# A change to a kernel

A Trainium2 kernel in raw Bass. Each change is traced through the code before it is run; then its result is given, and at the end why.

## The inputs

From the reference program:

~~~python
kernel_name = 'mk_prb_d1_jaxref_r4_513f70'
~~~

The reference program's inputs, by name, type and shape:

~~~text
L0_attn_x: float32 [1, 2048, 512]
L0_attn_slope_rate: float32 [16, 1, 1]
L0_attn_W_qkvu: float32 [2048, 512]
L0_attn_W_out: float32 [512, 512]
L0_ffn_w_router: float32 [512]
L0_ffn_wq: float32 [512, 2048]
L0_ffn_bq: float32 [2048]
L0_ffn_wk: float32 [512, 1024]
L0_ffn_bk: float32 [1024]
L0_ffn_wv: float32 [512, 1024]
L0_ffn_bv: float32 [1024]
L0_ffn_wo: float32 [2048, 512]
L0_ffn_w_gate: float32 [512, 2048]
L0_ffn_w_up: float32 [512, 2048]
L0_ffn_w_down: float32 [2048, 512]
L0_ffn_ln1_w: float32 [512]
L0_ffn_ln2_w: float32 [512]
~~~

## The kernel

This version passes the check below. Parts that the changes do not touch are left out, as marked.

~~~python
import math
import concourse.bass as bass
from concourse import mybir
from contextlib import ExitStack
P = 128
N_TOK, DM = 2048, 512
NH, DH = 16, 32
NK = DM // P
GROUP = 256
G = N_TOK // GROUP
CH = GROUP // P
N_TILES = N_TOK // P
SEL = N_TOK // 8
NS = SEL // P
FH, FKV, FD = 16, 8, 128
# ... lines 16 to 22 stand in the diff
    f32, f32r, bf16, i32 = mybir.dt.float32, mybir.dt.float32r, mybir.dt.bfloat16, mybir.dt.int32
    ALU, ACT = mybir.AluOpType, mybir.ActivationFunctionType
    V, S, T, Q = nc.vector, nc.scalar, nc.tensor, nc.gpsimd
    x_t = x.rearrange("(n p) d -> n p d", p=P)
# ... lines 27 to 33 left out
    with ctx:
        start_of_sbuf, end_of_sbuf = nc.sbuf_base + 31 & ~31, nc.sbuf_usable_end
        def at(name, kb, shape, dt=f32):
            offset = start_of_sbuf + int(kb * KB)
            size = math.prod(shape[1:]) * (2 if dt == bf16 else 4)
            assert offset + size <= end_of_sbuf, name
            return nc.alloc_sbuf_tensor_at(name, shape, dt, offset=offset)
        W_SPLIT = {q: tuple(at(f"W{q}{part}", 16 * n + 8 * i, [P, NK, DM], f32r) for i, part in enumerate("hl"))
                   for n, q in enumerate("KQVU")}
        raw = [at(f"raw{i}", kb, [P, 4, DM]) for i, kb in enumerate((124, 0, 8))]
        whi = [at(f"whi{i}", 16 + 16 * i, [P, 4, DM], f32r) for i in range(3)]
        wlo = [at(f"wlo{i}", 24 + 16 * i, [P, 4, DM], f32r) for i in range(3)]
        xTh, xTl = (at(n, kb, [P, 2, NK, GROUP], f32r) for n, kb in (("xTh", 64), ("xTl", 72)))
        KR = at("KR", 64, [P, FKV, SEL])
        x1, delta = (at(n, kb, [P, NS, DM]) for n, kb in (("x1", 64), ("delta", 68)))
        KT, QT, VT, UT = ([at(f"{n}{p}", 80 + 16 * p + 4 * i, [P, CH, DM] if n == "VT" else [P, NK, GROUP]) for p in range(2)]
                          for i, n in enumerate(("KT", "QT", "VT", "UT")))
        raw_w = {q: at(f"raw_{q}", kb, [P, NK, DM]) for q, kb in (("K", 80), ("V", 88), ("Q", 96), ("U", 104))}
        staged = at("staged", 80, [P, 2, 2 * SEL])
        rope1, rope2 = (at(n, kb, [P, 2, SEL]) for n, kb in (("rope1", 88), ("rope2", 90)))
        QR = [at(f"QR{i}", kb, [P, 4, SEL]) for i, kb in enumerate((112, 158, 96, 104))]
# ... lines 55 to 61 stand in the diff
        ties = at("ties", 128, [P, N_TOK], bf16)
        XA = at("XA", 132, [P, 2, NK, P])
        MR = at("MR", 154, [P, 2, 2 * P])
        hs = at("hs", 132, [P, NS, DM])
        marks = [at(f"marks{i}", 136 + 4 * i, [P, N_TOK], bf16) for i in range(2)]
        lag, ahead = (at(n, kb, [P, P]) for n, kb in (("lag", 136), ("ahead", 136.5)))
        score_rows = at("score_rows", 136, [N_TILES, P])
        dump = at("dump", 140, [P, DM])
        xsn = at("xsn", 136, [P, NS, DM])
        tab = at("tab", 140, [P, NS * 2 * FD])
        XR = [at(f"XR{i}", kb, [P, DM]) for i, kb in enumerate((140, 142, 190))]
        HTh, HTl = (at(n, kb, [P, NK, SEL], f32r) for n, kb in (("HTh", 144), ("HTl", 148)))
        CS = at("CS", 152, [P, 2, SEL])
        raw_out = at("raw_out", 144, [P, NK, DM])
        uoh, uol = ([at(f"{n}{i}", kb, [P, NK, P], f32r) for i, kb in enumerate(homes)]
                    for n, homes in (("uoh", (154, 132, 186)), ("uol", (156, 134, 188))))
        DEC, A = (at(n, kb, [P, NH, P]) for n, kb in (("DEC", 158), ("A", 166)))
        QD, KD = at("QD", 174, [P, NK, P]), at("KD", 176, [P, DM])
        qdec, sq = (at(n, kb, [P, NK, P]) for n, kb in (("qdec", 178), ("sq", 180)))
        state, state_dec = (at(n, kb, [P, NK, DH]) for n, kb in (("state", 184), ("state_dec", 186)))
        kdec = at("kdec", 182, [P, DM])
        uo = at("uo", 190, [P, 2, NK, P])
        park_l, park_h = (at(n, kb, [P, 2, NK, P], f32r) for n, kb in (("park_l", 190), ("park_h", 116)))
        sq_sum = at("sq_sum", 194.5, [P, P])
        SM, PR, PN = (at(n, kb, [P, 2, 3 * P]) for n, kb in (("SM", 166), ("PR", 169), ("PN", 172)))
        PT = at("PT", 175, [P, 2, 3 * P])
        OTh, OTl = (at(n, kb, [P, 2, SEL], f32r) for n, kb in (("OTh", 181), ("OTl", 183)))
        ao, sg = at("ao", 166, [P, NS, DM]), at("sg", 170, [P, 2, 2 * SEL])
        Woh, Wol = (at(n, kb, [P, NK, DM], f32r) for n, kb in (("Woh", 196), ("Wol", 204)))
        wr_b = at("wr_b", 214, [P, DM])
        ident = at("ident", 216, [P, P])
        below, above, ones_sq = (at(n, 216.5 + 0.25 * i, [P, P], bf16)
                                      for i, n in enumerate(("below", "above", "ones_sq")))
# ... lines 95 to 97 left out
        stats = at("stats", 220.875, [P, NX, 6])
# ... lines 99 to 101 left out
        bqkv = at("bqkv", 221.09375, [P, 2 * FKV + FH])
# ... lines 103 to 110 left out
        mv, var_eps, gain, shift, ms_all, r_all = col(2 * N_TILES), *(col(N_TILES) for _ in range(5))
        mv = mv.rearrange("p (n t) -> p n t", t=2)
        rstd = mv[:, :, 1]
# ... lines 114 to 116 left out
        score_all, n_ge, n_gt, n_eq, rank, chosen, place, before = (col(N_TILES) for _ in range(8))
# ... lines 118 to 120 left out
        def wide(w):
            return lambda i: w.rearrange("(k p) n -> p k n", p=P)[:, :, i * DM:(i + 1) * DM]
# ... lines 123 to 126 left out
        order = ["K0", "V0", "Q0", "V1", "Q1", "K1", "Q2", "O0", "Q3", "O1", "O2", "O3",
                 "G0", "U0", "G1", "U1", "D0", "G2", "U2", "D1", "G3", "U3", "D2", "D3"]
        block_of = {k: n for n, k in enumerate(order)}
# ... lines 130 to 134 left out
        unit_of_step = {1: 8, 2: 9, 3: 10, 4: 11, 5: 12, 6: 13, 8: 14, 9: 15}
        PT_AT, PV_AT, WO_AT = 2, 3, 4
        STEPS = FH + WO_AT
        late_outs = (13, 14, 15)
        out_steps = [0, 1, 2, 3, 4, 5, 7, 8, 10, 11, 12, 13, 14]
        out_at = {h: n for n, h in enumerate(out_steps)}
        bank_jobs = [("unit", u) for u in range(in_chunks)]
        for h in range(STEPS):
            bank_jobs += [("unit", unit_of_step[h])] if h in unit_of_step else []
# ... lines 144 to 147 left out
        def unit_needed(h):
            kv = h // (FH // FKV)
# ... lines 150 to 156 left out
        def value_bias(h):
            return bqkv[:, FKV + FH + h // (FH // FKV):FKV + FH + h // (FH // FKV) + 1]
# ... lines 159 to 163 left out
        load_at = {0: "Q3", 1: "O1", 3: "O2", 5: "O3", 7: "G0", 9: "U0", 10: "G1", 13: "U1", 19: "D0"}
        def ln_tiles(N):
            return [M for M in (2 * N + 7, 2 * N + 8) if NXN <= M < N_TILES]
        RANK, CHOOSE, INDEX, HIDDEN = 6, 10, 11, 12
        def ranked(N, position):
            return 4 * (N - RANK) + position if RANK <= N < RANK + N_TILES // 4 else None
        psum = ctx.enter_context(nc.psum_tensor("banks", [P, 8, 512], f32))
        B = [psum[:, n, :] for n in (0, 7, 1, 2, 4, 3, 6, 5)]
        sums = psum[:, 4:8, 0:P]
# ... lines 173 to 179 stand in the diff
            return (h % 4 + h // 4) % 4
        def by_row(h):
# ... lines 182 to 188 left out
        def chunk(tiles, N):
            return tiles[N // CH % 2][:, :, N % CH * P:(N % CH + 1) * P]
        def sems(names):
            return [ctx.enter_context(nc.semaphore(n)) for n in names.split()]
        class Chain:
            def __init__(self, eng, done):
                self.eng, self.done, self.n = eng, done, 0
            def link(self, ins):
# ... lines 197 to 204 stand in the diff
        part_in, out_w_in = sems("part_in out_w_in")
        w_raw_k, w_raw_q = sems("w_k_0 w_k_1 w_k_2 w_k_3"), sems("w_q_0 w_q_1 w_q_2 w_q_3")
        w_raw = dict(zip("VU", sems("w_raw_v w_raw_u")))
        picked, scattered = sems("picked scattered")
        consts, iota_ok, masks_ok, tok_ok, lag_ok = sems("consts iota_ok masks_ok tok_ok lag_ok")
        decays_ok, dec_ok, causal_ok = sems("decays_ok dec_ok causal_ok")
        k_w_hi, k_w_lo, q_w_hi, q_w_lo, v_w_hi, v_w_lo = sems("k_w_hi k_w_lo q_w_hi q_w_lo v_w_hi v_w_lo")
        u_w_hi, u_w_lo, o_w_hi, o_w_lo = sems("u_w_hi u_w_lo o_w_hi o_w_lo")
        var_ok, rstd_ok, xn_ok, score_ok, gains_ok = sems("var_ok rstd_ok xn_ok score_ok gains_ok")
        xt_ps, xt_hi, xt_lo, proj_ps, proj_sb = sems("xt_ps xt_hi xt_lo proj_ps proj_sb")
        q_dec, kt_ps, k_dec = sems("q_dec kt_ps k_dec")
        s_ps, masked, inter_ps, kv_ps, pv_ps = sems("s_ps masked inter_ps kv_ps pv_ps")
        state_dk, state_ok, uo_ok, sq_ok, sum_sq, rms_ps, ms_ok, r_ok = sems(
            "state_dk state_ok uo_ok sq_ok sum_sq rms_ps ms_ok r_ok")
        uo_hi, uo_lo, out_ps, base_ok, final_ok = sems("uo_hi uo_lo out_ps base_ok final_ok")
        turned_ps, turned_ok, compared, tied, counted = sems("turned_ps turned_ok compared tied counted")
        rank_ok, cnt_ps, oh_ok, idx_ps, idx_ok, pick_read = sems("rank_ok cnt_ps oh_ok idx_ps idx_ok pick_read")
        dve_chain, pool_chain, state_zero = sems("dve_chain pool_chain state_zero")
        fw_hi, fw_lo = sems("fw_hi fw_lo")
        var_s_ok, r_s_ok, hs_ok, ht_ps, tab_ps = sems("var_s_ok r_s_ok hs_ok ht_ps tab_ps")
        cs_ok, ht_hi, ht_lo, sel_ok = sems("cs_ok ht_hi ht_lo sel_ok")
        unit_ps, unit_b, rope_ok, value_ok = sems("unit_ps unit_b rope_ok value_ok")
        sc_ps, sm_ok, exp_ok, pn_ok, pt_ps, pt_ok = sems("sc_ps sm_ok exp_ok pn_ok pt_ps pt_ok")
        sum_ok, ot_ps, ot_hi, ot_lo, wo_ps = sems("sum_ok ot_ps ot_hi ot_lo wo_ps")
        gate_exp, gate_ok = sems("gate_exp gate_ok")
        ao_ok, g_ps, u_ps, sg_ok, mt_ok, mt_hi, mt_lo = sems("ao_ok g_ps u_ps sg_ok mt_ok mt_hi mt_lo")
        down_ps, delta_ok = sems("down_ps delta_ok")
        def last_use(b):
            if b < 3:
                return proj_ps, NPROJ * (G - 1) + 2 * (b + 2)
            k, i = order[b - 3][0], int(order[b - 3][1])
# ... lines 236 to 239 left out
        def proj_tiles(N):
            group = N // CH + 1
            return [NPROJ * group + PER_SLOT * (N % CH) + i for i in range(PER_SLOT)] if group < G else []
        def unit_at(N, position):
            return 4 * (N - (N_TILES - CH)) + position if N >= N_TILES - CH else None
        slots_of_chunks = range(-CH, N_TILES)
        block = ctx.enter_context(nc.Block())
        @block.sync
        def _(sp):
# ... lines 249 to 266 stand in the diff
                for part, src in enumerate((park_h, park_l)):
                    sp.dma_start(uo_all[N, part], src[:, N % 2].bitcast(f32).rearrange("p k m -> p (k m)"))\
                        .then_inc(uo_out[N % 2], 16)
            def load_uo(N):
# ... lines 271 to 274 left out
                elif N == 2:
                    sp.wait_ge(state_ok, N_TILES - 1)
                else:
                    sp.wait_ge(out_ps, N - NUO + 1)
                sp.wait_ge(uo_out[N % 2], 32 * (N // 2 + 1))
                for part, dst in enumerate((uoh, uol)):
                    sp.dma_start(dst[N % NUO][:].bitcast(f32).rearrange("p k m -> p (k m)"), uo_all[N, part])\
                        .then_inc(ur_in[N % NUO], 16)
            def load_x_again(N):
                if N < 2:
                    sp.wait_ge(tab_ps, 1)
                elif N < NXR:
                    for c in range(2):
                        sp.wait_ge(uo_out[c], 32 * N_TILES // 2)
                else:
                    sp.wait_ge(stored[N % NXR], 16 * (N // NXR))
                sp.dma_start(XR[N % NXR][:], x_t[N]).then_inc(xr_in[N % NXR], 16)
            def store(N):
                sp.wait_ge(final_ok, N + 1)
                sp.dma_start(out_t[N], XR[N % NXR][:]).then_inc(stored[N % NXR], 16)
            def load_block(b):
                k = order[b]
# ... lines 297 to 303 left out
            load_x(0)
            sp.dma_start(shead, s_head.partition_broadcast(P)).then_inc(shead_in, 16)
            load_x(1)
            sp.dma_start(shid, s_hid).then_inc(shid_in, 16)
            for k in range(NK):
                sp.dma_start(raw_w["K"][:, k, :], WT_v[:, k, DM:2 * DM]).then_inc(w_raw_k[k], 16)
            load_x(2)
            for k in range(NK):
                sp.dma_start(raw_w["Q"][:, k, :], WT_v[:, k, 0:DM]).then_inc(w_raw_q[k], 16)
            load_x(3)
            sp.dma_start(raw_w["V"][:], WT_v[:, :, 2 * DM:3 * DM]).then_inc(w_raw["V"], 16)
            sp.dma_start(wr_b[:], w_router.partition_broadcast(P)).then_inc(wr_in, 16)
            sp.dma_start(raw_w["U"][:], WT_v[:, :, 3 * DM:4 * DM]).then_inc(w_raw["U"], 16)
            load_x(4)
# ... lines 318 to 330 stand in the diff
                if NXN < N + XT_AHEAD + 1 < N_TILES:
                    load_turned(N + XT_AHEAD + 1)
                if N == RANK - 1:
# ... lines 334 to 336 left out
                    for s in range(NXN):
                        sp.wait_ge(xn_out[s], 16 * (N_TILES // NXN))
                    sp.dma_start(s_bc[:], scores.partition_broadcast(P)).then_inc(sbc_in, 16)
                if N == RANK + 2:
                    for dst, src in ((bqkv[:, 0:FKV], bk), (bqkv[:, FKV:FKV + FH], bq), (bqkv[:, FKV + FH:], bv),
# ... lines 342 to 363 left out
            for h in range(STEPS):
                if h in out_at:
                    n = out_at[h]
                    load_uo(n + NUO)
# ... lines 368 to 371 left out
                if h in load_at:
                    load_block(block_of[load_at[h]])
            for b in range(block_of["D0"] + 1, len(order)):
                load_block(b)
                if b == block_of["D0"] + 1:
                    for N in late_outs:
                        store(N)
            for c in range(NXR):
                sp.wait_ge(stored[c], 16 * len(range(c, N_TILES, NXR)))
        @block.scalar
        def _(act):
# ... lines 383 to 393 left out
            def xt_high(M):
                if M < NXN:
                    act.wait_ge(xt_ps, M + 1)
                    src = tiles4(xt_bank(M)[:])
                else:
                    act.wait_ge(xt_ok, M - NXN + 1)
                    src = XA[:, M % 2]
                act.wait_ge(proj_ps, NPROJ * max(M // CH - 1, 0))
                S.activation(xTh[:, M // CH % 2, :, M % CH * P:(M % CH + 1) * P], src, ACT.Copy).then_inc(xt_hi, 1)
            def evacuate(tile):
# ... lines 404 to 406 left out
                if j == 0:
                    used = CH * max(g - 1, 0)
                    if name == "K":
                        act.wait_ge(q_w_lo if g else k_w_lo, NK), act.wait_ge(s_ps, used), act.wait_ge(kt_ps, used)
                    if name == "Q":
                        act.wait_ge(q_w_lo, NK), act.wait_ge(s_ps, used), act.wait_ge(q_dec, used)
# ... lines 413 to 426 left out
            def mean_square(N):
                act.wait_ge(rms_ps, N + 1)
                S.activation(ms_all[:, N:N + 1], rms_bank(N)[:, 0:1], ACT.Identity, bias=eps_rms).then_inc(ms_ok, 1)
# ... lines 430 to 441 left out
            def block_hi(b):
                act.wait_ge(raw_in[b % 3], 16 * (b // 3 + 1))
                act.wait_ge(*last_use(b))
                S.activation(halves(b)[0][:], raw[b % 3][:], ACT.Copy).then_inc(fw_hi, 1)
# ... lines 446 to 481 left out
            for N in slots_of_chunks:
                tiles = proj_tiles(N)
                if N == N_TILES - 3:
                    block_hi(0)
# ... lines 486 to 492 stand in the diff
                if N == N_TILES - 3:
                    block_hi(1)
                if N == N_TILES - 2:
                    block_hi(3)
                if N + XT_AHEAD < N_TILES:
                    xt_high(N + XT_AHEAD)
                count_marks(ranked(N, 1))
# ... lines 500 to 507 stand in the diff
                if N >= 0:
                    act.wait_ge(uo_ok, N + 1)
# ... lines 510 to 515 left out
                if N == N_TILES - 3:
                    block_hi(2)
                if N == N_TILES - 2:
                    block_hi(4)
            act.wait_ge(sel_ok, NS)
            S.activation(gate, sel_score, ACT.Exp, scale=-1.0).then_inc(gate_exp, 1)
            def base(N):
                act.wait_ge(xr_in[N % NXR], 16 * (N // NXR + 1)), act.wait_ge(gains_ok, 1)
                S.activation(XR[N % NXR][:], XR[N % NXR][:], ACT.Identity, scale=gain[:, N:N + 1],
# ... lines 525 to 532 left out
            for h in range(STEPS):
                p, g = h - PT_AT, h - PV_AT
                if h == 1:
                    block_hi(block_of["Q2"])
                if h < FH:
# ... lines 538 to 544 left out
                if h == 1:
                    mean_square(N_TILES - 1)
                if 0 <= p < FH:
# ... lines 548 to 551 left out
                if h < FH - 2:
# ... lines 553 to 555 left out
                if h in hi_after:
                    block_hi(block_of[hi_after[h]])
                if 0 <= g < FH:
                    act.wait_ge(ot_ps, g + 1)
# ... lines 560 to 566 stand in the diff
                ins = S.activation(ao[:, t, :], B[6 + t][:], ACT.Copy, scale=gate[:, t:t + 1])
            ins.then_inc(ao_ok, 1)
            base(late_outs[0])
            base(late_outs[1])
            hidden_high(1)
            block_hi(block_of["G1"])
            base(late_outs[2])
            for j in range(4):
# ... lines 575 to 580 left out
                block_hi(block_of[f"G{j}"] + 3) if block_of[f"G{j}"] + 3 < len(order) else None
# ... lines 582 to 586 left out
                for b in range(block_of[f"G{j}"] + 4, (block_of[f"G{j + 1}"] if j < 3 else len(order)) + 3):
                    if b < len(order):
                        block_hi(b)
        @block.vector
        def _(dve):
            ch = Chain(dve, dve_chain)
            V.memset(minus_half, -0.5)
            V.memset(mean1, 1.0 / DM)
            V.memset(eps_rms, 1e-6).then_inc(consts, 1)
# ... lines 596 to 602 stand in the diff
                s = M % NX
                dve.wait_ge(rstd_ok, M + 1)
# ... lines 605 to 611 stand in the diff
                if M:
                    dve.wait_ge(score_ok, M)
                V.tensor_tensor_reduce(out=dump[:], in0=XN[M % NXN][:], in1=wr_b[:], scale=1.0, scalar=0.0, op0=ALU.mult,
                                       op1=ALU.add, accum_out=score_all[:, M:M + 1]).then_inc(score_ok, 1)
            def gains():
                ch.link(V.tensor_tensor(shift, mv[:, :, 0], rstd, ALU.mult))
                V.tensor_scalar(gain, rstd, 1.0, None, ALU.add)
                V.tensor_scalar(shift, shift, -1.0, None, ALU.mult).then_inc(gains_ok, 1)
            def xt_low(M):
                at = slice(M % CH * P, (M % CH + 1) * P)
                dve.wait_ge(xt_hi, M + 1)
                src = tiles4(xt_bank(M)[:]) if M < NXN else XA[:, M % 2]
                V.tensor_tensor(xTl[:, M // CH % 2, :, at], src, xTh[:, M // CH % 2, :, at].bitcast(f32),
                                ALU.subtract).then_inc(xt_lo, 1)
            def turned_norm(M):
                dve.wait_ge(xa_in[M % 2], 32 * ((M - NXN) // 2 + 1))
                both = MR[:, M % 2, :].rearrange("p (m t) -> p m t", t=2)
                V.tensor_tensor(XA[:, M % 2], XA[:, M % 2], both[:, :, 0].unsqueeze(1).to_broadcast([P, NK, P]),
                                ALU.subtract).then_inc(xt_sub, 1)
                dve.wait_ge(xt_sub, M - NXN + 1)
                V.tensor_tensor(XA[:, M % 2], XA[:, M % 2], both[:, :, 1].unsqueeze(1).to_broadcast([P, NK, P]),
                                ALU.mult).then_inc(xt_ok, 1)
            def scores_turned():
                dve.wait_ge(turned_ps, 1)
                V.tensor_copy(score_rows[:], pick_bank[0:N_TILES, 0:P]).then_inc(turned_ok, 1)
            def first_weights_lo(q, high, done, quarters=range(NK)):
                for k in quarters:
                    dve.wait_ge(high, k + 1)
                    V.tensor_tensor(W_SPLIT[q][1][:, k, :], raw_w[q][:, k, :], W_SPLIT[q][0][:, k, :].bitcast(f32),
                                    ALU.subtract).then_inc(done, 1)
# ... lines 642 to 655 left out
            def choose_tokens():
                dve.wait_ge(counted, N_TILES), dve.wait_ge(tied, N_TILES)
                ch.link(V.tensor_tensor(rank, n_ge, n_eq, ALU.add))
                V.tensor_scalar(chosen, rank, float(SEL), None, ALU.is_lt)
                V.tensor_scalar(chosen_b[:], rank, float(SEL), None, ALU.is_lt).then_inc(rank_ok, 1)
            def place_tokens():
                dve.wait_ge(cnt_ps, 1), dve.wait_ge(rank_ok, 1)
                ch.link(V.tensor_copy(n_gt, pick_bank[:, N_TILES:2 * N_TILES]))
                ch.link(V.tensor_tensor_scan(before, n_gt, n_ge, 0.0, ALU.add, ALU.bypass))
                ch.link(V.tensor_tensor(before, before, n_gt, ALU.subtract))
                V.tensor_tensor(place, pick_bank[:, 0:N_TILES], before, ALU.add).then_inc(pick_read, 1)
                ch.link(V.tensor_scalar(n_eq, chosen, -float(N_TOK), float(N_TOK), ALU.mult, ALU.add))
                dve.wait_ge(pick_read, 1)
                ch.link(V.tensor_tensor(place, place, n_eq, ALU.add))
# ... lines 670 to 672 left out
            def token_indices():
                dve.wait_ge(idx_ps, 1)
                V.tensor_copy(idx_f, pick_bank[:, 0:2 * NS]).then_inc(pick_read, 1)
                dve.wait_ge(pick_read, 2)
                for t in range(NS):
                    ins = V.scalar_tensor_tensor(out=idx[:, t:t + 1], in0=idx_f[:, 2 * t + 1:2 * t + 2],
                                                 scalar=float(P), in1=idx_f[:, 2 * t:2 * t + 1], op0=ALU.mult,
                                                 op1=ALU.add)
                ins.then_inc(idx_ok, 1)
            def mask(N):
                dve.wait_ge(s_ps, N + 1), dve.wait_ge(pv_ps, N), dve.wait_ge(dec_ok, 1)
                for r in range(4):
                    heads = slice(NK * r, NK * r + NK)
                    V.tensor_tensor(A[:, heads, :], tiles4(score_banks[r][:]), DEC[:, heads, :], ALU.mult)\
                        .then_inc(masked, 1)
# ... lines 688 to 690 left out
            def new_state(N):
                dve.wait_ge(kv_ps, N + 1), dve.wait_ge(state_dk, N + 1)
                V.tensor_tensor(state[:], turn_bank[:, 0:P].rearrange("p (k e) -> p k e", k=NK), state_dec[:], ALU.add)\
                    .then_inc(state_ok, 1)
# ... lines 695 to 699 left out
            def squares_summed(N):
                dve.wait_ge(sq_ok, N + 1), dve.wait_ge(rms_ps, N)
                V.tensor_reduce(out=sq_sum[:], in_=sq[:].rearrange("p k m -> p m k"), axis=mybir.AxisListType.X,
                                op=ALU.add).then_inc(sum_sq, 1)
            def normed(n, src):
# ... lines 705 to 707 left out
                ch.link(ins)
                V.tensor_scalar(ms_s, sumsq, 1.0 / DM, 1e-6, ALU.mult, ALU.add).then_inc(var_s_ok, 1)
# ... lines 710 to 713 left out
            def hidden_low(n):
                for k in range(NK):
                    dve.wait_ge(ht_hi, NK // 2 * n + k // 2 + 1)
                    V.scalar_tensor_tensor(out=HTl[:, k, :], in0=B[k // 2][:, (k % 2) * SEL:(k % 2 + 1) * SEL],
                                           scalar=ln12[:, n, k:k + 1], in1=HTh[:, k, :].bitcast(f32), op0=ALU.mult,
                                           op1=ALU.subtract).then_inc(ht_lo, 1)
# ... lines 720 to 729 left out
            def low_of(dst, src, high, done):
                V.tensor_tensor(dst, src, high.bitcast(f32), ALU.subtract).then_inc(done, 1)
            def stage(u):
                k, p = units[u]
                if k[0] == "V":
                    return
                n = kq_count(u) - 1
                dve.wait_ge(unit_ps, u + 1), dve.wait_ge(cs_ok, 1), dve.wait_ge(part_in, 16 * 5)
                if n:
                    dve.wait_ge(rope_ok, n)
                half = P // 2
                for i in range(2):
                    head = 4 * int(k[1]) + 2 * p + i + (FKV if k[0] == "Q" else 0)
                    src, bias = job_bank("unit", u)[:, i * SEL:(i + 1) * SEL], bqkv[:, head:head + 1]
                    V.scalar_tensor_tensor(out=rope1[:, i, :], in0=src, scalar=bias, in1=CS[:, 0, :], op0=ALU.add,
                                           op1=ALU.mult)
                    for a, b in ((0, half), (half, 0)):
                        ins = V.scalar_tensor_tensor(out=rope2[a:a + half, i, :], in0=src[b:b + half],
                                                     scalar=bias[b:b + half], in1=CS[b:b + half, 1, :], op0=ALU.add,
                                                     op1=ALU.mult)
                ins.then_inc(unit_b, 1)
                if u >= in_chunks:
                    dve.wait_ge(unit_b, n + 1)
                    V.tensor_tensor(unit_dst(u), rope1[:], rope2[:], ALU.add).then_inc(rope_ok, 1)
            def in_position(N, position):
                compare(ranked(N, position))
                u = unit_at(N, position)
                if u is not None:
                    stage(u)
            def uo_low(N):
                dve.wait_ge(uo_hi, N + 1)
                low_of(park_l[:, N % 2], uo[:, N % 2], park_h[:, N % 2], uo_lo)
            def final(N):
                dve.wait_ge(out_ps, N + 1), dve.wait_ge(base_ok, N + 1)
                dve.wait_ge(r_ok, 1 + N // (N_TILES // 2))
                V.scalar_tensor_tensor(out=XR[N % NXR][:], in0=job_bank("out", N)[:], scalar=r_all[:, N:N + 1],
                                       in1=XR[N % NXR][:], op0=ALU.mult, op1=ALU.add).then_inc(final_ok, 1)
# ... lines 767 to 769 left out
            for M in range(CH):
                ln_stats(M)
            for M in range(CH):
                ln_norm(M)
            first_weights_lo("K", k_w_hi, k_w_lo, (0,))
            for M in range(CH):
# ... lines 776 to 778 left out
            for M in range(CH, NXN):
                ln_stats(M)
            for M in range(CH, NXN):
                ln_norm(M)
            first_weights_lo("V", v_w_hi, v_w_lo)
            xt_low(CH)
            first_weights_lo("U", u_w_hi, u_w_lo)
            ln_stats(NXN)
            router(0)
            ln_norm(NXN)
            for N in slots_of_chunks:
                if N >= 0:
# ... lines 791 to 799 stand in the diff
                if N == HIDDEN:
                    dve.wait_ge(picked, 16 * 2 * NS)
                    normed(0, xsn)
                for M in ln_tiles(N) if N > -CH else []:
                    ln_stats(M)
# ... lines 805 to 810 stand in the diff
                    key_decayed(N)
                for M in ln_tiles(N) if N > -CH else []:
                    router(M - NXN)
                    ln_norm(M)
                if N == RANK - 2:
                    for M in range(N_TILES - NXN, N_TILES):
                        router(M)
# ... lines 818 to 828 stand in the diff
                    place_tokens()
                if N < N_TILES - CH:
# ... lines 831 to 838 left out
                if N >= N_TILES - CH:
# ... lines 840 to 844 left out
            for h in range(STEPS):
                g = h - PV_AT
                if h < FH:
# ... lines 848 to 853 left out
                                                     op1=ALU.min, accum_out=ntop[:, h % 2, t:t + 1])
                    ins.then_inc(sm_ok, 1)
# ... lines 856 to 861 stand in the diff
                        dve.wait_ge(pn_ok, h - 1)
                    V.reciprocal(pinv[:, h % 2, :], psum_[:, h % 2, :]).then_inc(sum_ok, 1)
                if FH - 2 <= h < FH:
                    dve.wait_ge(sum_ok, h + 1), dve.wait_ge(pt_ps, h - 1)
                    for t, cols in ((0, slice(0, P)), (1, slice(P, 3 * P))):
# ... lines 867 to 873 stand in the diff
                if 0 <= g < FH:
                    dve.wait_ge(ot_hi, g + 1)
                    if g >= 2:
                        dve.wait_ge(wo_ps, g - 1)
                    V.scalar_tensor_tensor(out=OTl[:, g % 2, :], in0=B[5][:, 0:SEL], scalar=value_bias(g),
                                           in1=OTh[:, g % 2, :].bitcast(f32), op0=ALU.add, op1=ALU.subtract)\
                        .then_inc(ot_lo, 1)
                if h == 1:
                    dve.wait_ge(gate_exp, 1)
                    ch.link(V.tensor_scalar(gate, gate, 1.0, None, ALU.add))
                    V.reciprocal(gate, gate).then_inc(gate_ok, 1)
            dve.wait_ge(wo_ps, FH)
            for t in range(NS):
                ins = V.tensor_tensor(x1[:, t, :], xsn[:, t, :], B[6 + t][:], ALU.add)
            ch.link(ins)
# ... lines 889 to 912 left out
        def _(pool):
# ... lines 914 to 935 left out
            def ln_rstd(tiles):
                pool.wait_ge(var_ok, tiles[-1] + 1), pool.wait_ge(consts, 1)
                s = slice(tiles[0], tiles[-1] + 1)
                Q.tensor_tensor(rstd[:, s], var_eps[:, s], minus_half[:, s], ALU.pow).then_inc(rstd_ok, len(tiles))
            def out_rms(part):
                pool.wait_ge(ms_ok, (part + 1) * N_TILES // 2)
# ... lines 942 to 946 left out
            def out_weights_lo():
                pool.wait_ge(o_w_hi, 1)
                for k in range(NK):
                    ins = Q.tensor_tensor(Wol[:, k, :], raw_out[:, k, :], Woh[:, k, :].bitcast(f32), ALU.subtract)
                ins.then_inc(o_w_lo, 1)
            def q_decayed(N):
                pool.wait_ge(inter_ps, N), pool.wait_ge(decays_ok, 3), pool.wait_ge(proj_sb, NPROJ * (N // CH) + 4)
                Q.tensor_tensor(qdec[:], chunk(QT, N), QD[:], ALU.mult).then_inc(q_dec, 1)
            def state_decayed(N):
                pool.wait_ge(state_ok, N), pool.wait_ge(state_zero, 1), pool.wait_ge(decays_ok, 3)
# ... lines 957 to 968 left out
            def block_lo(b):
                pool.wait_ge(fw_hi, b + 1)
                high, low = halves(b)
                for k in range(4):
                    ins = Q.tensor_tensor(low[:, k, :], raw[b % 3][:, k, :], high[:, k, :].bitcast(f32), ALU.subtract)
                ins.then_inc(fw_lo, 1)
            for M in range(CH):
                ln_rstd([M])
            Q.memset(state[:], 0.0).then_inc(state_zero, 1)
            ln_rstd(range(CH, NXN))
            pool.wait_ge(decays_ok, 4)
            for n in range(NH):
                ins = Q.affine_select(out=DEC[:, n, :], in_=DEC[:, n, :], compare_op=ALU.is_ge, fill=0.0, base=0,
# ... lines 982 to 991 stand in the diff
                    gather()
                if N == N_TILES // 2 + 1:
                    out_rms(0)
                if N == N_TILES - 3:
                    block_lo(0)
                    block_lo(1)
                if N == N_TILES - 2:
                    block_lo(2)
                    rotated(0)
                    block_lo(3)
# ... lines 1002 to 1005 left out
                if N == N_TILES - 1:
                    block_lo(4)
                    rotated(4)
                    rotated(6)
                    block_lo(5)
# ... lines 1011 to 1019 left out
            for h in range(STEPS):
                if h == 1:
                    block_lo(block_of["Q2"])
                if h in hi_after:
# ... lines 1024 to 1031 stand in the diff
                if t == 0:
                    for c in range(NXR):
                        pool.wait_ge(stored[c], 16 * len(range(c, N_TILES, NXR)))
# ... lines 1035 to 1038 left out
        def _(pe):
# ... lines 1040 to 1044 left out
            def transposed(M):
# ... lines 1046 to 1048 left out
                for k in range(NK):
                    ins = T.transpose(xt_bank(M)[:, k * P:(k + 1) * P], XN[M][:, k * P:(k + 1) * P], ident[:])
                ins.then_inc(xt_ps, 1)
            def project(tile):
# ... lines 1053 to 1055 left out
                if i == 0 and g:
                    pe.wait_ge(xt_lo, CH * (g + 1))
# ... lines 1058 to 1062 left out
                if tile == 0:
                    pe.wait_ge(xt_hi, CH)
                    for n, (w, xt) in enumerate(((w_split[0], xTh), (w_split[0], xTl), (w_split[1], xTh))):
                        for k, half in ((k, half) for k in range(NK) for half in range(2)):
                            if half == 0 and n != 1:
                                pe.wait_ge(k_w_lo if n else k_w_hi, k + 1)
                            if n == 1 and k == half == 0:
                                pe.wait_ge(xt_lo, CH)
# ... lines 1071 to 1090 left out
                                           start=m % steps == 0, stop=m % steps == steps - 1)
                    if step == steps - 1:
                        ins.then_inc(proj_ps, 1)
# ... lines 1094 to 1099 stand in the diff
                    pe.wait_ge(pick_read, 1)
                if N == INDEX + 1:
                    pe.wait_ge(pick_read, 2)
                for j in range(NK):
                    for r in range(4):
                        rows = slice(DH * r, DH * r + DH)
                        ins = T.matmul(score_banks[r][:, j * P:(j + 1) * P], chunk(KT, N)[rows, j, :],
                                       chunk(QT, N)[rows, j, :], start=True, stop=True)
# ... lines 1108 to 1115 stand in the diff
                bank_free(("out", N))
                for k in range(NK):
                    ins = split_matmuls(job_bank("out", N)[:], (uoh[N % NUO][:, k, :], uol[N % NUO][:, k, :]), (Woh[:, k, :], Wol[:, k, :]),
                                        k == 0, k == NK - 1)
                ins.then_inc(out_ps, 1)
            def keys_turned(N):
                pe.wait_ge(xt_lo, NXN), pe.wait_ge(state_ok, N)
                for k in range(NK):
# ... lines 1124 to 1130 stand in the diff
                for j in range(NK):
                    for r in range(4):
                        rows, c = slice(DH * r, DH * r + DH), DH * column_of(4 * j + r)
# ... lines 1134 to 1136 left out
                for h in range(NH):
                    c = DH * column_of(h)
                    ins = T.matmul(sum_of(h // 4)[c:c + DH], VT[N // CH % 2][:, N % CH, DH * h:DH * h + DH],
                                   A[:, by_row(h), :], start=False, stop=True, skip_group_check=True)
                ins.then_inc(pv_ps, 1)
            def new_keys_values(N):
                pe.wait_ge(k_dec, N + 1)
                for h in range(NH):
                    j, r = h // 4, h % 4
                    cols = slice(DH * h, DH * h + DH)
                    ins = T.matmul(turn_bank[DH * r:DH * r + DH, j * DH:(j + 1) * DH], kdec[:, cols],
                                   VT[N // CH % 2][:, N % CH, cols], start=True, stop=True)
                ins.then_inc(kv_ps, 1)
            def scores_turned():
                pe.wait_ge(score_ok, N_TILES), pe.wait_ge(masked, 4 * RANK)
                T.transpose(pick_bank[0:N_TILES, 0:P], score_all, ident[:]).then_inc(turned_ps, 1)
            def count_chosen():
                pe.wait_ge(rank_ok, 1), pe.wait_ge(tok_ok, 1), pe.wait_ge(masked, 4 * CHOOSE + 4)
                T.matmul(pick_bank[:, 0:N_TILES], above[:], chosen_b[:], start=True, stop=True)
                T.matmul(pick_bank[:, N_TILES:2 * N_TILES], ones_sq[:], chosen_b[:], start=True, stop=True)\
                    .then_inc(cnt_ps, 1)
            def index_chosen():
                pe.wait_ge(oh_ok, 1), pe.wait_ge(masked, 4 * INDEX + 4)
                for t in range(NS):
                    for n in range(N_TILES):
                        ins = T.matmul(pick_bank[:, 2 * t:2 * t + 2], one_hot[:, n, t * P:(t + 1) * P], tok2[:, n, :],
                                       start=n == 0, stop=n == N_TILES - 1)
                ins.then_inc(idx_ps, 1)
            def rotations_turned():
                pe.wait_ge(picked, 16 * 2 * NS), pe.wait_ge(masked, 4 * HIDDEN + 8)
# ... lines 1167 to 1202 left out
            def unit(u):
                k, p = units[u]
                b = block_of[k]
# ... lines 1206 to 1233 left out
            for N in slots_of_chunks:
                if N < 0:
# ... lines 1236 to 1241 left out
                        transposed(N + XT_AHEAD)
                    in_position(N, 3)
# ... lines 1244 to 1253 stand in the diff
                    hidden_transposed(0)
                if N == RANK - 1:
# ... lines 1256 to 1265 stand in the diff
                    new_keys_values(N)
                in_position(N, 3)
            for h in range(STEPS):
                if h == 0:
                    pe.wait_ge(ms_ok, N_TILES - 1)
                if h < FH:
                    kv = h // (FH // FKV)
                    pe.wait_ge(rope_ok, kq_count(unit_needed(h) - 1)), pe.wait_ge(masked, 4 * N_TILES)
# ... lines 1274 to 1281 left out
                if h in unit_of_step:
                    unit(unit_of_step[h])
# ... lines 1284 to 1286 left out
                if 0 <= p < FH:
                    pe.wait_ge(pn_ok, p + 1), pe.wait_ge(pt_ok, p), pe.wait_ge(ms_ok, N_TILES)
# ... lines 1289 to 1293 left out
                g = h - PV_AT
                if 0 <= g < FH:
                    kv = g // (FH // FKV)
# ... lines 1297 to 1303 left out
                if g >= 0:
                    b = block_of[f"O{g // 4}"]
# ... lines 1306 to 1309 left out
                    for t in range(NS):
                        rows = slice(t * P, (t + 1) * P)
                        ins = split_matmuls(B[6 + t][:], (OTh[:, g % 2, rows], OTl[:, g % 2, rows]),
                                            (high[:, g % 4, :], low[:, g % 4, :]), g == 0, g == FH - 1)
# ... lines 1314 to 1319 left out
            def gate_up(j):
                for k, done, first in (("G", g_ps, 0), ("U", u_ps, 2)):
                    b = block_of[f"{k}{j}"]
# ... lines 1323 to 1331 left out
            def down(j):
                b = block_of[f"D{j}"]
# ... lines 1334 to 1345 left out
            for k in order[block_of["G0"]:]:
# ... lines 1347 to 1351 left out
def kernel(**inputs):
# ... lines 1353 to 1356 left out
    rows = W["L0_attn_x"].reshape(N_TOK, DM)
# ... lines 1358 to 1360 left out
    own = np.arange(DM).reshape(NK, 4, DH)
    turned = np.concatenate([np.roll(own[j], j, axis=0).ravel() for j in range(NK)])
    qkvu = W["L0_attn_W_qkvu"]
    qkvu = np.concatenate([qkvu[:3 * DM], qkvu[3 * DM:][turned]])
# ... lines 1365 to 1368 left out
    data = {
        "x": rows, "xT": rows.reshape(N_TILES, P, NK, P).transpose(0, 3, 2, 1).reshape(N_TOK, DM), "WT": qkvu.T, "WoT": W["L0_attn_W_out"][:, turned].T,
# ... lines 1371 to 1374 left out
    data["bq"], data["bk"], data["bv"] = (tile_major(data[n], m) for n, m in (("bq", FH), ("bk", FKV), ("bv", FKV)))
# ... lines 1376 to 1380 left out
    ln_all = nc.dram_tensor("ln_all", [N_TILES, 2 * P], mybir.dt.float32).ap()
    xn_all = nc.dram_tensor("xn_all", [N_TOK, DM], mybir.dt.float32).ap()
    uo_all = nc.dram_tensor("uo_all", [N_TILES, 2, P, DM], mybir.dt.float32).ap()
    out = nc.dram_tensor("out", [N_TOK, DM], mybir.dt.float32, kind="ExternalOutput").ap()
# ... lines 1385 to 1387 left out
~~~

## The check

Each version is built for the chip and then run in the instruction-level simulator with its race detector on. The run must end, and the outputs must be finite and agree with the reference within bounds. A version can fail by a data race, a semaphore race, a deadlock, NaN or inf, wrong values, a read of memory that it has not written, or a refusal by the build. The simulator fills memory that was never written with NaN and refuses most reads of bytes that still belong to an earlier tile.

## Change 1, to the kernel above

~~~diff
--- before.py
+++ after.py
@@ -16,7 +16,7 @@
 NPROJ = 8
 PER_SLOT = NPROJ // CH
 XT_AHEAD = 4
-NX, NXN, NXR, NUO = 3, 4, 3, 3
+NX, NXN, NXR, NUO = 4, 4, 3, 3
 KB = 1024
 def build(nc, x, xT, WT, WoT, s_hid, s_head, w_router, wq, bq, wk, bk, wv, bv, wo, w_gate, w_up,
           w_down, ln1, ln2, rope, scores, ln_all, xn_all, uo_all, out):
@@ -55,7 +55,7 @@
         MTh, MTl = ([at(f"MT{i}{part}", kb, [P, 4, SEL], f32r) for i, kb in enumerate(homes)]
                     for part, homes in (("h", (112, 158, 96, 104)), ("l", (116, 162, 100, 108))))
         VA = [at(f"VA{i}", kb, [P, NS, DM]) for i, kb in enumerate((92, 120))]
-        X = at("X", 120, [P, NX, DM])
+        X = [at(f"X{i}", kb, [P, DM]) for i, kb in enumerate((120, 122, 124, 112))]
         XN = [at(f"XN{i}", kb, [P, DM]) for i, kb in enumerate((126, 128, 130, 212))]
         s_bc = at("s_bc", 120, [P, N_TOK])
         one_hot = at("one_hot", 120, [P, N_TILES, SEL], bf16)
@@ -173,7 +173,7 @@
         score_banks = [B[0], B[1], B[6], B[7]]
         out_bank, turn_bank, pick_bank, tab_bank = B[4], B[5], B[0], B[6]
         def rms_bank(N):
-            return pick_bank if N == N_TILES - 2 else out_bank
+            return pick_bank if N in (N_TILES - 3, N_TILES - 2) else out_bank
         def sum_of(j):
             return sums[:, j, :]
         def column_of(h):
@@ -197,8 +197,8 @@
                 self.n += 1
                 ins.then_inc(self.done, 1)
                 self.eng.wait_ge(self.done, self.n)
-        x_in, xn_out = sems("x_in_0 x_in_1 x_in_2"), sems("xn_out_0 xn_out_1 xn_out_2 xn_out_3")
-        ln_out, xt_sub, xt_ok = sems("ln_out_0 ln_out_1"), *sems("xt_sub xt_ok")
+        x_in, xn_out = sems("x_in_0 x_in_1 x_in_2 x_in_3"), sems("xn_out_0 xn_out_1 xn_out_2 xn_out_3")
+        ln_out, xt_sub, xt_ok = sems("ln_out_0 ln_out_1 ln_out_2 ln_out_3"), *sems("xt_sub xt_ok")
         xa_in, uo_out = (sems(f"{n}_even {n}_odd") for n in ("xa_in", "uo_out"))
         xr_in, stored, raw_in, ur_in = (sems(f"{n}_0 {n}_1 {n}_2") for n in ("xr_in", "stored", "raw_in", "ur_in"))
         shead_in, shid_in, wr_in, sbc_in, score_out = sems("shead_in shid_in wr_in sbc_in score_out")
@@ -249,18 +249,18 @@
             def load_x(M):
                 if M >= NX:
                     sp.wait_ge(xn_ok, M - NX + 1)
-                sp.dma_start(X[:, M % NX, :], x_t[M]).then_inc(x_in[M % NX], 16)
+                sp.dma_start(X[M % NX][:], x_t[M]).then_inc(x_in[M % NX], 16)
             def store_xn(M):
                 sp.wait_ge(xn_ok, M + 1)
                 sp.dma_start(xn_t[M], XN[M % NXN][:]).then_inc(xn_out[M % NXN], 16)
             def store_ln(M):
                 sp.wait_ge(rstd_ok, M + 1)
-                sp.dma_start(ln_all[M].rearrange("(p t) -> p t", t=2), mv[:, M, :]).then_inc(ln_out[M % 2], 16)
+                sp.dma_start(ln_all[M].rearrange("(p t) -> p t", t=2), mv[:, M, :]).then_inc(ln_out[M % NXN], 16)
             def load_turned(M):
                 if M >= NXN + 2:
                     sp.wait_ge(xt_lo, M - 1)
                 sp.dma_start(XA[:, M % 2].rearrange("p k t -> p (k t)"), xT_t[M]).then_inc(xa_in[M % 2], 16)
-                sp.wait_ge(ln_out[M % 2], 16 * ((M - NXN) // 2 + 1))
+                sp.wait_ge(ln_out[M % NXN], 16 * (M // NXN))
                 sp.dma_start(MR[:, M % 2, :], ln_all[M].partition_broadcast(P)).then_inc(xa_in[M % 2], 16)
             def store_uo(N):
                 sp.wait_ge(uo_lo, N + 1)
@@ -318,13 +318,14 @@
             for M in range(NXN):
                 store_xn(M)
             load_x(NXN + 1)
+            load_x(NXN + 2)
             sp.dma_start(raw_out[:], WoT_v).then_inc(out_w_in, 16)
             for N in slots_of_chunks:
                 if N == -1:
                     load_turned(N + XT_AHEAD + 1)
                 for M in ln_tiles(N):
-                    if M + 2 < N_TILES:
-                        load_x(M + 2)
+                    if M + 3 < N_TILES:
+                        load_x(M + 3)
                     store_ln(M)
                 for M in ln_tiles(N):
                     store_xn(M)
@@ -486,7 +487,7 @@
                 in_position(N, 0, tiles)
                 count_marks(ranked(N, 0))
                 in_position(N, 1, tiles)
-                if 1 <= N < N_TILES - 1:
+                if 1 <= N < N_TILES - CH:
                     mean_square(N - 1)
                 if N == HIDDEN + 1:
                     hidden_high(0)
@@ -500,8 +501,9 @@
                 if N == -2:
                     weights_hi("U", u_w_hi)
                 in_position(N, 2, tiles)
+                if N >= N_TILES - CH:
+                    mean_square(N - 1)
                 if N == N_TILES - 1:
-                    mean_square(N - 1)
                     block_hi(5)
                 if N == 1:
                     out_weights_hi()
@@ -560,7 +562,8 @@
                     if g >= 2:
                         act.wait_ge(wo_ps, g - 1)
                     S.activation(OTh[:, g % 2, :], B[5][:, 0:SEL], ACT.Identity, bias=value_bias(g)).then_inc(ot_hi, 1)
-            block_hi(block_of["U0"])
+                if h == FH + 1:
+                    block_hi(block_of["U0"])
             act.wait_ge(var_s_ok, 2)
             act.wait_ge(gate_ok, 1)
             for t in range(NS):
@@ -596,7 +599,7 @@
             def ln_stats(M):
                 s = M % NX
                 dve.wait_ge(x_in[s], 16 * (M // NX + 1))
-                ch.link(V.bn_stats(stats[:, s, :], X[:, s, :]))
+                ch.link(V.bn_stats(stats[:, s, :], X[s][:]))
                 ch.link(V.bn_aggr(mv[:, M, :], stats[:, s, :]))
                 V.tensor_scalar(var_eps[:, M:M + 1], mv[:, M, 1:2], 1e-5, None, ALU.add).then_inc(var_ok, 1)
             def ln_norm(M):
@@ -605,7 +608,7 @@
                 if M >= NXN:
                     dve.wait_ge(xn_out[M % NXN], 16 * (M // NXN)), dve.wait_ge(score_ok, M - NXN + 1)
                     dve.wait_ge(xt_ps, min(M - NXN + 1, NXN))
-                V.tensor_scalar(XN[M % NXN][:], X[:, s, :], mv[:, M, 0:1], rstd[:, M:M + 1], ALU.subtract,
+                V.tensor_scalar(XN[M % NXN][:], X[s][:], mv[:, M, 0:1], rstd[:, M:M + 1], ALU.subtract,
                                 ALU.mult).then_inc(xn_ok, 1)
             def router(M):
                 dve.wait_ge(wr_in, 16), dve.wait_ge(xn_ok, M + 1)
@@ -791,9 +794,10 @@
                     mask(N)
                 if N == -1:
                     xt_low(N + XT_AHEAD)
-                if 1 <= N < N_TILES - 1:
+                if N == INDEX:
+                    token_indices()
+                if 1 <= N < N_TILES - CH:
                     squares_summed(N - 1)
-                if N >= 1:
                     uo_low(N - 1)
                 if N == CHOOSE:
                     choose_tokens()
@@ -805,6 +809,9 @@
                 if 0 <= N < N_TILES - 2:
                     key_decayed(N)
                 in_position(N, 0)
+                if N >= N_TILES - CH:
+                    squares_summed(N - 1)
+                    uo_low(N - 1)
                 if NXN <= N + XT_AHEAD < N_TILES:
                     turned_norm(N + XT_AHEAD)
                 if N == N_TILES - 2:
@@ -818,11 +825,7 @@
                 if N == RANK - 1:
                     gains()
                     scores_turned()
-                if N == INDEX:
-                    token_indices()
                 in_position(N, 1)
-                if N == N_TILES - 1:
-                    squares_summed(N - 1)
                 if CH + 1 < N + XT_AHEAD < N_TILES:
                     xt_low(N + XT_AHEAD)
                 if N == CHOOSE:
@@ -856,6 +859,8 @@
                 if h == 0:
                     squares_summed(N_TILES - 1)
                     uo_low(N_TILES - 1)
+                if h <= PV_AT and h in unit_of_step:
+                    stage(unit_of_step[h])
                 if h < FH:
                     dve.wait_ge(exp_ok, h + 1)
                     if h >= 2:
@@ -867,7 +872,7 @@
                         ins = V.tensor_scalar(PN[:, h % 2, cols], PR[:, h % 2, cols], pinv[:, h % 2, t:t + 1], None,
                                               ALU.mult)
                     ins.then_inc(pn_ok, 1)
-                if h in unit_of_step:
+                if h > PV_AT and h in unit_of_step:
                     stage(unit_of_step[h])
                 if h in out_at:
                     final(out_at[h])
@@ -982,10 +987,10 @@
                                       pattern=[[1, P]], channel_multiplier=-1)
             ins.then_inc(dec_ok, 1)
             for N in slots_of_chunks:
+                if N >= 0:
+                    q_decayed(N)
                 if ln_tiles(N):
                     ln_rstd(ln_tiles(N))
-                if N >= 0:
-                    q_decayed(N)
                 if N == HIDDEN:
                     rows_rms(0)
                 if N == INDEX:
@@ -1024,8 +1029,9 @@
                     block_lo(block_of[hi_after[h]])
                 if h == 2:
                     out_rms(1)
+            block_lo(block_of["U0"])
             rows_rms(1)
-            for b in (block_of["U0"], *range(block_of["G1"], len(order))):
+            for b in range(block_of["G1"], len(order)):
                 block_lo(b)
             for t in range(NS):
                 pool.wait_ge(delta_ok, t + 1)
@@ -1094,6 +1100,8 @@
             def score(N):
                 pe.wait_ge(proj_sb, NPROJ * (N // CH) + 6), pe.wait_ge(masked, 4 * N)
                 pe.wait_ge(uo_ok, N), pe.wait_ge(sq_ok, N)
+                if N == N_TILES - 1:
+                    pe.wait_ge(ms_ok, N - 1)
                 if N == RANK:
                     pe.wait_ge(turned_ok, 1)
                 if N == CHOOSE + 1:
@@ -1108,8 +1116,8 @@
                 ins.then_inc(s_ps, 1)
             def rms(N):
                 pe.wait_ge(sum_sq, N + 1), pe.wait_ge(consts, 1)
-                if N == N_TILES - 2:
-                    pe.wait_ge(masked, 4 * N_TILES)
+                if N in (N_TILES - 3, N_TILES - 2):
+                    pe.wait_ge(masked, 4 * N + 8)
                 T.matmul(rms_bank(N)[:, 0:1], sq_sum[:], mean1, start=True, stop=True).then_inc(rms_ps, 1)
             def project_out(N):
                 pe.wait_ge(o_w_hi, 1), pe.wait_ge(o_w_lo, 1), pe.wait_ge(ur_in[N % NUO], 32 * (N // NUO + 1))
@@ -1124,7 +1132,7 @@
                     ins = T.transpose(turn_bank[:, k * P:(k + 1) * P], chunk(KT, N)[:, k, :], ident[:])
                 ins.then_inc(kt_ps, 1)
             def attend(N):
-                pe.wait_ge(q_dec, N + 1), pe.wait_ge(state_ok, N), pe.wait_ge(state_zero, 1), pe.wait_ge(ms_ok, min(N, N_TILES - 2))
+                pe.wait_ge(q_dec, N + 1), pe.wait_ge(state_ok, N), pe.wait_ge(state_zero, 1), pe.wait_ge(ms_ok, min(N, N_TILES - 3))
                 pe.wait_ge(proj_sb, NPROJ * (N // CH) + 6), pe.wait_ge(masked, 4 * N + 4)
                 if N == HIDDEN + 1:
                     pe.wait_ge(ht_hi, NK // 2), pe.wait_ge(ht_lo, NK), pe.wait_ge(cs_ok, 1)
@@ -1244,10 +1252,12 @@
                     continue
                 score(N)
                 in_position(N, 0)
+                if N == INDEX:
+                    index_chosen()
                 if N < N_TILES - 1:
                     keys_turned(N)
                 in_position(N, 1)
-                if 1 <= N < N_TILES - 1:
+                if 1 <= N < N_TILES - CH:
                     rms(N - 1)
                 if N == HIDDEN + 1:
                     rotations_turned()
@@ -1256,10 +1266,8 @@
                     scores_turned()
                 if N == CHOOSE:
                     count_chosen()
-                if N == INDEX:
-                    index_chosen()
                 in_position(N, 2)
-                if N == N_TILES - 1:
+                if N >= N_TILES - CH:
                     rms(N - 1)
                 attend(N)
                 if N < N_TILES - 1:
~~~

### Trace

1. The diff, hunk by hunk.
- NX 3→4. X becomes four tiles at 120, 122, 124 and 112 KiB; `stats` grows to [P,4,6].
- `rms_bank`: 13 and 14 in B[0].
- Semaphores x_in_3, ln_out_2, ln_out_3; `ln_out` indexed by M % 4.
- SP: extra `load_x(NXN + 2)`, loop loads M+3.
- ACT: `mean_square` later for N = 14; `block_hi(U0)` at h = 17.
- DVE: X operands; `token_indices` earlier; `squares_summed`/`uo_low` moved for N = 14, 15; `stage` earlier for h ≤ 4.
- Pool: `q_decayed` before `ln_rstd`; `block_lo(U0)` before `rows_rms(1)`.
- PE: `score(15)` waits ms_ok 14; `rms` waits masked 4N+8; `attend` waits min(N,13); `index_chosen` earlier; `rms(13)` later.

2. Space. X[0..2] cover 120-126, the old X bytes. X[3] covers 112-114. `raw_w["U"]` ends at 112, UT[1] (108+4) ends at 112, `park_h` starts at 116. Only QR[0] and the MT tile at 112 overlap. The last X[3] reader is `ln_norm(15)` at N = 4 (2N+7). DVE then runs `router(15)` at N = 4, with `dve.wait_ge(xn_ok, M + 1)` = 16, so that read has completed long before the rotated Q units near N = 14. `s_bc` at 120 is loaded after all xn_out counts, as its printed waits show. These overlaps close.

3. `stats`: 4·6·4 = 96 bytes from 220.875 ends at 220.96875; formerly 72 bytes. `bqkv` starts at 221.09375. Lines 99-101 are left out, so a tile there starting below 220.96875 cannot be excluded; 72 bytes rounded up to 32 is already 96. Nothing printed shows an overlap.

4. X ring. `load_x(5)` waits xn_ok 2, `load_x(6)` waits 3; DVE normalises 0..3 before its loop. N=-2: ln_tiles [4], load 7 waits xn_ok 4. N=-1: loads 8, 9 wait 5, 6; `ln_norm(5)` needs store_xn(1), already issued. N=1: tiles 9, 10, loads 12, 13 wait 9, 10. N=2: tiles 11, 12 load 14, 15; afterwards none. The wait is M+3−4+1 = M, the same as the old M+2−3+1. Every tile loads once, `x_in[s]` reaches 16·(M//4+1), and a slot's next load follows xn_ok, so two loads never share a count.

5. ln_out: is a count reachable from different stores? Stores start at M = 4. `load_turned(4)` wants 16, `load_turned(8)` wants 16·2 = 32 on ln_out[0] (stores 4, 8). At N = 3 store 12 has already been issued on the same semaphore, and the Trainium skill's DMA page ("Bandwidth & Descriptors") warns that in-flight DMAs sharing a semaphore can fill a count early. Before the change, `load_turned(8)` wanted 48 from stores 4, 6, 8 with 10 and 12 issued: more stores outstanding of the same kind. The exposure shrinks: same-semaphore stores are now four tiles apart. Store 8 was issued at N = 0, and store 12 at N = 2 waits rstd_ok 13, behind DVE's `mask(2)` and a full slot of work. A residual risk on real timing, narrower than in the accepted version.

6. rms(13) in B[0] = bank 0. At N = 14 PE has issued score(14); `rms(13)` waits masked 4·13+8 = 60, i.e. mask(14) has read bank 0. DVE runs mask(14) before `squares_summed(13)`, so no cycle. ACT reads it in `mean_square(13)`; score(15), the next writer of B[0], waits ms_ok 14 = reads 0..13. rms(14) waits 64 after mask(15); the h = 0 step waits ms_ok 15. `sums` is banks 4-7 = B[4], B[7], B[6], B[1], so attend never writes B[0]. The last out_bank use in the loop is rms(12), read at ms_ok 13, which `min(N, 13)` covers. Reader and writer both call `rms_bank`.

7. Deadlock around N = 14. DVE: mask(14), stage(0) (unit_ps 1 from PE position 0), squares_summed(13), uo_low(13). PE: score(14), unit 0, keys_turned, unit 1, unit 2, rms(13), attend(14). ACT: positions 0 and 1, block_hi(3), position 2, mean_square(13). rms(13) needs sum_sq 14, whose inputs sq_ok 14 were demanded already by score(14). block_hi(3) needs block 0's units, before rms in PE order. attend(14) follows without needing ms_ok 14. At N = 15 squares_summed(14) moves ahead of position 1, and uo_low(14) behind stage(4), whose unit is in PE position 0. uo_hi(15) reuses park slot 1 of tile 13, lowered at N = 14. No cycle.

8. index_chosen at N = 11. DVE: mask(11), then `token_indices` waits idx_ps 1. PE: score(11), position 0, index_chosen waiting oh_ok 1 and masked 48. mask(11) precedes the DVE wait; ranks and places are made at N = 10. The oh_ok producer lies in omitted lines next to `place_tokens`. PE position 0 evacuates through ACT, and DVE's position 0 compares nothing since ranked(11) is None. score(12) still waits pick_read 2. No cycle.

9. Pool swap. `q_decayed(N)` needs inter_ps N and proj_sb 8(N//2)+4. `ln_rstd` of slot N needs var_ok from stats that DVE issues after mask(N), which needs score(N), itself requiring proj_sb +6 and uo_ok N. The new front wait is thus implied by work the old one already needed.

10. U0 is block 13; `fw_hi` is a count, so block 12 (G0) must go first. `load_block(U1)` at h = 13 reuses raw[0] holding G0, so G0's conversion must come near there for SP to supply later finals; hi_after itself is left out. At h = 17 the last use of block 10 (O2) is head 11, done at PE h = 15. Pool takes U0 after its loop, still before G1, and `rows_rms(1)` no longer delays it. Count order holds.

11. stage(8..11) at h = 1..4 before the exp_ok wait. PE's `unit(...)` at step h stands after the scores and before its pn_ok wait, which needs only pn h−1. Squares_summed(15) stays ahead at h = 0. Targets are QR[1] at 158, whose old DEC was read by mask(15) earlier on DVE, and the KR half. Stages 5 and later remain in place. No loop forms.

12. Semaphores total near 150 of the 256 on the core, of which some are reserved. The riskiest new access is rms(13) into bank 0, closed by masked 60 before and `pe.wait_ge(ms_ok, N - 1)` after. Remaining doubt is in the ln_out counts, the omitted columns after `stats`, and hi_after. The forecast is a pass.

Verdict before the run: it passes the check (chance of passing: 84 in 100).

### Result

The version passed the check. It also gave the right result on a Trainium2 chip.

## Why change 1 passed

A near version failed with a semaphore race:

~~~text
SemaphoreRace: SP (I-242) waits for semaphore $109 ln_out_1 >= 16, which can be met by SP (I-219) (incremented it to 16) and also by SP (I-231) (incremented it to 32): on hardware the wait may pass after either.
~~~

From that version to this one:

~~~diff
--- before.py
+++ after.py
@@ -199,5 +199,5 @@
                 self.eng.wait_ge(self.done, self.n)
         x_in, xn_out = sems("x_in_0 x_in_1 x_in_2 x_in_3"), sems("xn_out_0 xn_out_1 xn_out_2 xn_out_3")
-        ln_out, xt_sub, xt_ok = sems("ln_out_0 ln_out_1"), *sems("xt_sub xt_ok")
+        ln_out, xt_sub, xt_ok = sems("ln_out_0 ln_out_1 ln_out_2 ln_out_3"), *sems("xt_sub xt_ok")
         xa_in, uo_out = (sems(f"{n}_even {n}_odd") for n in ("xa_in", "uo_out"))
         xr_in, stored, raw_in, ur_in = (sems(f"{n}_0 {n}_1 {n}_2") for n in ("xr_in", "stored", "raw_in", "ur_in"))
@@ -256,10 +256,10 @@
             def store_ln(M):
                 sp.wait_ge(rstd_ok, M + 1)
-                sp.dma_start(ln_all[M].rearrange("(p t) -> p t", t=2), mv[:, M, :]).then_inc(ln_out[M % 2], 16)
+                sp.dma_start(ln_all[M].rearrange("(p t) -> p t", t=2), mv[:, M, :]).then_inc(ln_out[M % NXN], 16)
             def load_turned(M):
                 if M >= NXN + 2:
                     sp.wait_ge(xt_lo, M - 1)
                 sp.dma_start(XA[:, M % 2].rearrange("p k t -> p (k t)"), xT_t[M]).then_inc(xa_in[M % 2], 16)
-                sp.wait_ge(ln_out[M % 2], 16 * ((M - NXN) // 2 + 1))
+                sp.wait_ge(ln_out[M % NXN], 16 * (M // NXN))
                 sp.dma_start(MR[:, M % 2, :], ln_all[M].partition_broadcast(P)).then_inc(xa_in[M % 2], 16)
             def store_uo(N):
~~~

The tight place is the `ln_out` counts once NX is 4. In the near version `load_turned(5)` runs in slot 0 after `store_ln(5)` and `store_ln(7)`. Both increment `ln_out[1]`, so its wait for 16 can be met at 16 or 32, as the message says; I-219 and I-231 are those stores, since they are the first two increments of that semaphore.

The passing kernel before the change had the same modulo 2. What protected it is inferred from code order, not run. `store_ln(7)` waits for `rstd_ok` 8, which comes from `ln_rstd([7, 8])` and hence needs x tile 8. With NX 3, `load_x(M + 2)` issued load 8 after store 5; with `load_x(M + 3)` it goes out before store 5, so nothing ties store 5 to store 7.

With `ln_out[M % NXN]` the next store on that semaphore is 9, issued in slot 1, after the wait. For `load_turned(6)`, stores 6 and 10 are both out, but store 10 needs x tile 10, whose load was issued after store 6.

That argument leans on queue order of completions. The Trainium skill's DMA page says completion is not FIFO per issuing engine, so the simulator pass does not prove this on a chip; one correct chip run is reported. The deciding rule, one wait value met by different increments, is the message's; it applies where the increment that the wait did not count is ordered neither after the wait nor after the increments that it counted.

The trace in hindsight. The forecast was right. Step 5 decided it, only in part. It found the right semaphores and the wider spacing, but tested tiles 4, 8 and 12, not the pair 5 and 7, and did not see that the deeper x prefetch removes the old ordering.

Step 5 is incomplete in "with 10 and 12 issued": `ln_tiles(3)` is 13 and 14, so store 14 was also issued before `load_turned(8)`.

Steps 1 and 11 are false on the moved stages. The code has `PT_AT, PV_AT, WO_AT = 2, 3, 4`, so `h <= PV_AT` moves only stages 8 to 10, at h = 1 to 3. Stage 11, at h = 4, stays in its old place, after the `exp_ok` wait.

The result settles the doubts on bytes after `stats`, the bank of `rms(13)`, the earlier `index_chosen`, and `hi_after`, as far as the simulator checks them. Steps 3, 8 and 10 rested partly on left-out lines; step 12's semaphore total was an estimate. Step 5's residual risk on a chip stays open beyond the one correct run.

To carry over. When a load ring is deepened, check which later DMA issues were ordered behind earlier ones only through the old position of those loads. Then, for each semaphore shared by several stores, list the stores already issued at each wait and what orders the later behind the earlier.
